# A change to a kernel

A Trainium2 kernel in raw Bass. Each change is traced through the code before it is run; then its result is given, and at the end why.

## The inputs

From the reference program:

~~~python
kernel_name = 'mk_cond_seq_d2_seqx_r4_d72e26'
~~~

The reference program's inputs, by name, type and shape:

~~~text
x: float32 [32, 256, 256]
cond_2048: float32 [32, 512]
mask_BxS_ff1: float32 [32, 256]
mask_BxS_ik0: int32 [32, 256]
L0_cond_norm_w: float32 [256]
L0_cond_norm_b: float32 [256]
L0_cond_q_w: float32 [256, 256]
L0_cond_q_b: float32 [256]
L0_cond_k_w: float32 [256, 256]
L0_cond_k_b: float32 [256]
L0_cond_v_w: float32 [256, 256]
L0_cond_v_b: float32 [256]
L0_cond_emb_w: float32 [512, 512]
L0_cond_emb_b: float32 [512]
L0_cond_sb_norm_w: float32 [256]
L0_cond_sb_norm_b: float32 [256]
L0_cond_out_w: float32 [256, 256]
L0_cond_out_b: float32 [256]
L1_cond_norm_scale: float32 [256]
L1_cond_norm_bias: float32 [256]
L1_cond_Wq: float32 [256, 256]
L1_cond_bq: float32 [256]
L1_cond_Wk: float32 [256, 256]
L1_cond_bk: float32 [256]
L1_cond_Wv: float32 [256, 256]
L1_cond_bv: float32 [256]
L1_cond_film_emb_W: float32 [512, 512]
L1_cond_film_emb_b: float32 [512]
L1_cond_film_norm_scale: float32 [256]
L1_cond_film_norm_bias: float32 [256]
L1_cond_film_out_W: float32 [256, 256]
L1_cond_film_out_b: float32 [256]
~~~

## The kernel

This version passes the check below. Parts that the changes do not touch are left out, as marked.

~~~python
from contextlib import ExitStack
import numpy as np
import concourse.bass as bass
from concourse import mybir
F32 = mybir.dt.float32
F32R = mybir.dt.float32r
I32 = mybir.dt.int32
ALU = mybir.AluOpType
ACT = mybir.ActivationFunctionType
AX = mybir.AxisListType
B = 32
T = 256
D = 256
H = 16
DH = 16
E = 512
EPS = 1e-5
NEG = -1.0e30
# ... lines 19 to 25 stand in the diff
EARLY = {(B + 1, 6): 0, (B + 2, 4): 1}
def ok(n):
    return 0 <= n < B
def landed(n, ring, copies=1):
    return 16 * copies * (n // ring + 1)
# ... lines 31 to 37 stand in the diff
    with ExitStack() as ctx:
        def sb(name, shape, dt=F32, scope=ctx):
            return scope.enter_context(nc.sbuf_tensor("sb_" + name, shape, dt))
        def sem(name):
            return ctx.enter_context(nc.semaphore(name))
        psT = [ctx.enter_context(nc.psum_tensor(f"psT{i}", [128, 1024], F32)) for i in range(2)]
        psMM = ctx.enter_context(nc.psum_tensor("psM", [128, 1024], F32))
        psM = [psMM[:, 512 * i:512 * i + 512] for i in range(2)]
        psY = ctx.enter_context(nc.psum_tensor("psY", [128, 512], F32))
        psX = ctx.enter_context(nc.psum_tensor("psX", [128, 512], F32))
        Woh = [sb(f"Woh{l}", [128, 2, D]) for l in range(2)]
        Wol = [sb(f"Wol{l}", [128, 2, D]) for l in range(2)]
        W0h, W0l = sb("W0h", [128, 3, 2, D]), sb("W0l", [128, 3, 2, D])
        W1h, W1l = sb("W1h", [128, 3, 2, D]), sb("W1l", [128, 3, 2, D])
        with ExitStack() as first:
            heads_of = [[sb(f"{c}s{i}", [128, 8, T], scope=first) for c in "QK"] for i in range(RING)]
            Qs, Ks = ([pair[w] for pair in heads_of] for w in range(2))
        later = [sb(f"v{i}", [128, 2, T]) for i in range(8 * RING)]
        Vp = [sb(f"Vp{i}", [128, 2, H, 17]) for i in range(RING)]
        ident = sb("ident", [128, 128])
        xt = [sb(f"xt{i}", [128, 2, D]) for i in range(2)]
        xn = sb("xn", [128, 2, D])
        xT = sb("xT", [128, 2, T])
        xT2 = sb("xT2", [128, 2, T])
        qp = [sb(f"qp{i}", [128, 2, 2, T]) for i in range(2)]
        yT = [sb(f"yT{i}", [128, 4, T]) for i in range(2)]
        yr = sb("yr", [128, 2, D])
        Yn = [sb(f"Yn{i}", [128, 2, D]) for i in range(2)]
        rb = sb("rb", [128, 5, D])
# ... lines 67 to 73 stand in the diff
        st = sb("st", [128, 4, 6])
        mv = sb("mv", [128, 4, 2])
        ve = sb("ve", [128, 4])
        rs = sb("rs", [128, 4])
# ... lines 78 to 82 left out
        bq = sb("bq", [128, 8])
        col = sb("col", [128, 2, 18])
        cT = sb("cT", [128, 4, B])
        FA = sb("FA", [128, 2, 2, B])
        FB = sb("FB", [128, 2, 2, B])
        kT = sb("kT", [128, 2, B])
        mT = sb("mT", [128, 2, B])
        diag = sb("diag", [128, 128])
        BD = sb("BD", [128, 4, 136])
# ... lines 92 to 96 left out
        xTl = [sb(f"xTl{i}", [128, 2, T]) for i in range(2)]
        with ExitStack() as first:
            EW = sb("EW", [128, 2, 4, 2 * D], scope=first)
        with ExitStack() as first:
            P = [sb(f"P{i}", [128, 1024], scope=first) for i in range(4)]
        last = [sb(f"w{i}", [128, 2, T]) for i in range(8)]
        with ExitStack() as first:
            W0 = sb("W0", [128, 3, 2, D], scope=first)
            W1 = sb("W1", [128, 3, 2, D], scope=first)
# ... lines 106 to 112 stand in the diff
        own = [sb(f"u{i}", [128, 2, T]) for i in range(13)]
        W = [[w[:, n, :, :] for n in range(3)] + [Wo[l][:, :, :]] for l, w in enumerate((W0, W1))]
        units = [u[:, :, :] for u in own + later + last]
# ... lines 116 to 129 left out
        ob = unit()
        R = [psT[0][:, 0:512], psT[0][:, 512:1024], psT[1][:, 0:512], psT[1][:, 512:1024],
             psM[0][:, :], psM[1][:, :], psY[:, :], psX[:, :]]
# ... lines 133 to 139 stand in the diff
        s_lw = [sem(f"s_lw{i}") for i in range(3)]
        s_qm, s_qf, s_hi, s_lo = (sem(f"s_{n}") for n in ("qm", "qf", "hi", "lo"))
        s_in = [[sem(f"s_{c}in{i}") for i in range(RING)] for c in "qk"]
        s_vm, s_v = sem("s_vm"), sem("s_v")
        s_sm, s_mx, s_cx, s_ct, s_cs = (sem(f"s_{n}") for n in ("sm", "mx", "cx", "ct", "cs"))
        s_cin = [sem(f"s_cin{i}") for i in range(2)]
        s_sT, s_ex, s_pv, s_ye, s_yt, s_yd, s_yr, s_y = (
            sem(f"s_{n}") for n in ("sT", "ex", "pv", "ye", "yt", "yd", "yr", "y"))
# ... lines 148 to 154 stand in the diff
        e_kr = [sem(f"e_kr{i}") for i in range(2)]
        e_out = sem("e_out")
        (e_f0, e_f1, e_o0, e_o1, e_tr, e_k, e_q, e_v, e_kt, e_qt, e_kv, e_y) = (
            sem(f"e_{n}") for n in ("f0", "f1", "o0", "o1", "tr", "k", "q", "v", "kt", "qt", "kv", "y"))
        (e_u0, e_u1, e_t0, e_t1, e_xn, e_xT, e_ke, e_kn, e_vk, e_qe, e_yn) = (
            sem(f"e_{n}") for n in ("u0", "u1", "t0", "t1", "xn", "xT", "ke", "kn", "vk", "qe", "yn"))
        (e_h0, e_h1, e_x1, e_st0, e_st1, e_xl, e_dq, e_mk, e_mq, e_bd, e_ken, e_yd, e_ob) = (
            sem(f"e_{n}") for n in ("h0", "h1", "x1", "st0", "st1", "xl", "dq", "mk", "mq", "bd", "ken", "yd",
                                    "ob"))
        e_xb, e_xo, e_rs0, e_rs1, e_qs = (sem(f"e_{n}") for n in ("xb", "xo", "rs0", "rs1", "qs"))
        e_hh0, e_hh1, e_hl0, e_hl1, e_kd, e_kb, s_wo = (
            sem(n) for n in ("e_hh0", "e_hh1", "e_hl0", "e_hl1", "e_kd", "e_kb", "s_wo"))
# ... lines 167 to 173 left out
            if t == 4:
                eng.wait_ge(s_pv, 4 * B)
        @block.sync
# ... lines 177 to 209 stand in the diff
                    sp.wait_ge(s_sT, 8 * (n - RING) + 8)
                dst, b = (Qs, Ks)[w][n % RING], s_in[w][n % RING]
                for r, part in enumerate(((0, 1, 0), (0, 0, 1))[w]):
                    sp.dma_start(dst[r:128:4, :, :], qp[w][:, part, :, :]).then_inc(b, 16)
                if w:
                    for o in range(2):
                        sp.dma_start(dst[64 * o + 7:64 * o + 64:32, :, :],
                                     md[n].rearrange("c (a t) -> c a t", a=1).to_broadcast([2, 8, T])).then_inc(b, 16)
                else:
                    sp.dma_start(dst[SHIFTS, :, :], zero[:, :]).then_inc(b, 16)
            def c_in(n):
                sp.wait_ge(s_cs, n + 1)
                sp.dma_start(Qs[n % RING][SHIFTS, :, :], ct[:, :]).then_inc(s_cin[n % 2], 16)
# ... lines 223 to 234 left out
            def second(t):
# ... lines 236 to 239 left out
                if ok(t - 1):
# ... lines 241 to 243 left out
                    sp.dma_start(kr[n % 2][:, 0, :], nd[n:n + 1, :].to_broadcast([128, T])).then_inc(e_kr[n % 2], 16)
# ... lines 245 to 248 left out
            for t in range(TURNS):
                if ok(t + 2):
                    sp.wait_ge(s_xn, t + 1)
# ... lines 252 to 263 stand in the diff
                        yload(n)
                for i in range(8):
                    if (t, i) in EARLY:
# ... lines 267 to 269 left out
            sp.wait_ge(e_out, 16 * B)
        @block.gpsimd
        def _(g):
# ... lines 273 to 284 stand in the diff
                    g.wait_ge(s_xn, n)
                k = slice(0, 2)
                g.tensor_scalar(ve[:, k], mv[:, k, 1], EPS, None, ALU.add).then_inc(s_rs, 1)
                g.wait_ge(s_rs, 3 * n + 1)
                g.tensor_tensor(rs[:, k], ve[:, k], ph[:, :], ALU.pow).then_inc(s_rs, 1)
                g.tensor_scalar(nm[:, k], mv[:, k, 0], -1.0, 0.0, ALU.mult, ALU.add).then_inc(s_rs, 1)
                g.wait_ge(s_rs, 3 * n + 3)
                if n >= 1:
                    g.wait_ge(s_xtr, n)
                for k in range(2):
                    ins = g.tensor_scalar(xn[:, k, :], xt[n % 2][:, k, :], nm[:, k:k + 1], rs[:, k:k + 1],
                                          ALU.add, ALU.mult)
                ins.then_inc(s_xn, 1)
            def ynorm(n):
# ... lines 299 to 302 left out
                g.tensor_scalar(ve[:, k], mv[:, k, 1], EPS, None, ALU.add).then_inc(s_yr, 1)
                g.wait_ge(s_yr, 3 * n + 1)
                g.tensor_tensor(rs[:, k], ve[:, k], ph[:, :], ALU.pow).then_inc(s_yr, 1)
                g.tensor_scalar(nm[:, k], mv[:, k, 0], -1.0, 0.0, ALU.mult, ALU.add).then_inc(s_yr, 1)
# ... lines 307 to 309 left out
                for k in range(2):
                    ins = g.tensor_scalar(Yn[n % 2][:, k, :], yr[:, k, :], nm[:, 2 + k:3 + k], rs[:, 2 + k:3 + k],
                                          ALU.add, ALU.mult)
                ins.then_inc(s_y, 1)
            def split(n, w):
                g.wait_ge(s_qf, 2 * n + w + 1)
                g.tensor_scalar(qp[w][:, 0, :, :].bitcast(F32R), qp[w][:, 1, :, :], 1.0, 0.0, ALU.mult, ALU.add)\
                    .then_inc(s_hi, 1)
                g.wait_ge(s_hi, 2 * n + w + 1)
                g.tensor_tensor(qp[w][:, 1, :, :].bitcast(F32R), qp[w][:, 1, :, :], qp[w][:, 0, :, :], ALU.subtract)\
                    .then_inc(s_lo, 1)
            def csplit(n):
# ... lines 322 to 326 left out
                g.tensor_scalar(hi.bitcast(F32R), c, 1.0, 0.0, ALU.mult, ALU.add).then_inc(s_cx, 1)
                g.wait_ge(s_cx, 2 * n + 1)
                g.tensor_tensor(lo.bitcast(F32R), c, hi, ALU.subtract).then_inc(s_cx, 1)
            g.wait_ge(p_pool, 3)
            xnorm(0)
            for i in range(RING):
# ... lines 333 to 341 stand in the diff
                g.tensor_tensor(xb[n % 2], xr[n % 3], ob0, ALU.add).then_inc(e_xb, 1)
            def rs_(n, l, used):
                k = slice(2 * l, 2 * l + 2)
# ... lines 345 to 347 left out
                g.tensor_scalar(ve[:, k], mv[:, k, 1], EPS, None, ALU.add).then_inc(e_rs[l], 1)
# ... lines 349 to 351 left out
                g.tensor_tensor(ve[:, k], mv[:, k, 0], rs[:, k], ALU.mult).then_inc(e_rs[l], 1)
                g.wait_ge(e_rs[l], 4 * n + 3)
                g.tensor_scalar(nm[:, k], ve[:, k], -1.0, None, ALU.mult).then_inc(e_rs[l], 1)
            def xo_(n):
                g.wait_ge(e_xn, n + 1)
                g.tensor_tensor(x1[n % 7], x1[n % 7], ob1, ALU.add).then_inc(e_xo, 1)
            def kb_(n):
# ... lines 359 to 361 left out
                g.tensor_tensor(kb[:, 0, :], kx[:, :], bq[:, 4:6], ALU.add).then_inc(e_kb, 1)
                g.wait_ge(e_kb, 2 * n + 1)
                g.tensor_tensor(kb[:, 1, :], bq[:, 4:6], kb[:, 0, :], ALU.subtract).then_inc(e_kb, 1)
            def ken_(n):
# ... lines 366 to 368 left out
                for i in range(2):
                    ins = g.tensor_scalar(ken[:, i, :], ke[:, i, :], kd2[:, i:i + 1], 1.0, ALU.mult, ALU.mult)
                ins.then_inc(e_ken, 1)
            def hl_(n):
# ... lines 373 to 375 left out
                g.tensor_tensor(hl[1][n % 2].bitcast(F32R), hb[1][n % 2], hh[1][n % 2], ALU.subtract).then_inc(e_hl1, 1)
            def qs_(n):
                g.wait_ge(e_mq, n + 1)
                q4 = tq[n % 2].rearrange("p k (h d) -> p (k h) d", d=DH)
                g.tensor_tensor(q4, q4, qm[:, :].rearrange("p (h a) -> p h a", a=1).to_broadcast([128, 2 * H, DH]),
                                ALU.add).then_inc(e_qs, 1)
# ... lines 382 to 398 left out
            for t in range(TURNS):
                for i in range(8):
# ... lines 401 to 404 left out
                    if i == 4 and ok(t):
                        split(t, 0)
                    if i == 5 and ok(t - 2):
# ... lines 408 to 419 stand in the diff
                                   ACT.Identity)
            ins.then_inc(p_act, 1)
            a.wait_ge(p_act, 1)
            def exps(t, i):
                n, g = stage(t, i, LAG_S)
                if ok(n):
# ... lines 426 to 429 left out
                    a.activation(P[G % 4][:, :], psT[G % 2][:, :], ACT.Exp).then_inc(s_ex, 1)
            def xturned(n):
# ... lines 432 to 434 left out
                a.activation(xT[:, :, :].bitcast(F32R), psX[:, :].rearrange("p (k t) -> p k t", k=2),
                             ACT.Identity).then_inc(s_xT, 1)
            def qk(n, w):
                a.wait_ge(s_qm, 2 * n + w + 1)
                if n >= 1:
                    a.wait_ge(s_in[w][(n - 1) % RING], landed(n - 1, RING, (4, 5)[w]))
                for o in range(2):
                    ins = a.activation(qp[w][:, 1, o, :], psX[:, T * o:T * o + T], ACT.Identity,
                                       bias=bq[:, 2 * w + o:2 * w + o + 1])
                ins.then_inc(s_qf, 1)
            def vmask(n):
                a.wait_ge(s_vm, n + 1)
                if n >= RING:
                    a.wait_ge(s_pv, 4 * (n - RING) + 4)
                for k in range(2):
                    ins = a.activation(Vp[n % RING][:, k, :, 0:16],
                                       psX[:, 256 * k:256 * k + 256].rearrange("p (h d) -> p h d", d=DH),
                                       ACT.Identity, scale=mT[:, k, n:n + 1])
                ins.then_inc(s_v, 1)
            def cturned(n):
# ... lines 455 to 457 left out
                a.activation(ct[:, :].bitcast(F32R), psY[0:64, 0:128], ACT.Identity).then_inc(s_cs, 1)
            def yturn(n, gr):
                a.wait_ge(s_pv, 4 * n + gr + 1)
                if n >= 2:
                    a.wait_ge(s_yt, 2 * n - 2)
# ... lines 463 to 468 stand in the diff
                    ins = a.activation(ub[l][n % 2][:, d, :], src[:, d, :], ACT.Identity,
                                       bias=FB[:, l, d, n:n + 1], scale=FA[:, l, d, n:n + 1])
                ins.then_inc(e_u[l], 1)
# ... lines 472 to 476 left out
            def xn_(n):
# ... lines 478 to 482 left out
                for i in range(2):
                    ins = a.activation(xn[:, i, :], x1[n % 7][:, i, :], ACT.Identity, bias=nm[:, i:i + 1],
                                       scale=rs[:, i:i + 1])
                ins.then_inc(e_xn, 1)
            def yn_(n):
# ... lines 488 to 490 left out
                for i in range(2):
                    ins = a.activation(yn[n % 2][:, i, :], yr[:, i, :], ACT.Identity, bias=nm[:, 2 + i:3 + i],
                                       scale=rs[:, 2 + i:3 + i])
                ins.then_inc(e_yn, 1)
            def xT_(n):
# ... lines 496 to 500 left out
                a.activation(xT1[n % 2].bitcast(F32R), r_tr, ACT.Identity).then_inc(e_xT, 1)
# ... lines 502 to 509 left out
            def vk_(n):
# ... lines 511 to 513 left out
                for i in range(2):
                    ins = a.activation(vk[n % 2][:, i, :], r_v[:, i, :], ACT.Identity, scale=kT[:, i, n:n + 1])
                ins.then_inc(e_vk, 1)
            def hh_(n, l):
# ... lines 518 to 520 left out
                a.activation(hh[l][n % 2].bitcast(F32R), hb[l][n % 2], ACT.Identity).then_inc(e_hh[l], 1)
# ... lines 522 to 526 left out
            def kn_(n):
# ... lines 528 to 530 left out
                a.activation(kn[n % 2], r_kt, ACT.Identity).then_inc(e_kn, 1)
            def second(t):
# ... lines 533 to 554 left out
                    xT_(t - 1)
                if ok(t - 5):
                    hh_(t - 5, 1)
# ... lines 558 to 584 stand in the diff
                    xturned(t)
                if i == 2 and ok(t - 4):
                    yturn(t - 4, 2)
# ... lines 588 to 608 left out
        def _(v):
            def stats(n, k):
                if k == 0:
                    v.wait_ge(s_x[n % 2], landed(n, 2))
                    if n >= 1:
                        v.wait_ge(s_xn, n)
                v.bn_stats(st[:, k, :], xt[n % 2][:, k, :]).then_inc(s_st, 1)
                v.wait_ge(s_st, 4 * n + 2 * k + 1)
                v.bn_aggr(mv[:, k, :], st[:, k, :]).then_inc(s_st, 1)
            stats(0, 0)
            stats(0, 1)
            v.wait_ge(s_ld[0], 16 * LOADS[0])
            v.tensor_scalar(mr3[:, :], irow[:, :], 1, None, ALU.is_equal).then_inc(p_mneg, 1)
            v.wait_ge(p_mneg, 1)
            v.tensor_scalar(keep[:, :], mr3[:, :], -1.0, 1.0, ALU.mult, ALU.add).then_inc(p_mneg, 1)
            v.wait_ge(p_mneg, 2)
            v.tensor_scalar(mr3[:, :], mr3[:, :], NEG, None, ALU.mult).then_inc(p_mneg, 1)
            v.tensor_scalar(mr2[:, :], mrow[:, :], -1.0, 1.0, ALU.mult, ALU.add).then_inc(p_ve, 1)
            v.wait_ge(p_ve, 1)
            v.tensor_scalar(mr2[:, :], mr2[:, :], -1000000.0, None, ALU.mult).then_inc(p_ve, 1)
            v.wait_ge(p_ve, 2)
# ... lines 630 to 675 stand in the diff
                    v.wait_ge(s_cx, 2 * n - 2)
                v.tensor_reduce(cm[n % 2][:, 4 * j:4 * j + 4], psMM[:, :].rearrange("p (k t) -> p k t", k=4),
                                AX.X, ALU.max, negate=True).then_inc(s_mx, 1)
            def xlow(n):
# ... lines 680 to 682 left out
                v.tensor_tensor(xT2[:, :, :].bitcast(F32R), psX[:, :].rearrange("p (k t) -> p k t", k=2),
                                xT[:, :, :], ALU.subtract).then_inc(s_xl, 1)
            def divide(n, k):
# ... lines 686 to 688 left out
                ps = psY[:, :].rearrange("p (h d) -> p h d", d=32)
                v.reciprocal(rd[:, :], ps[:, :, 16]).then_inc(s_yd, 1)
                v.wait_ge(s_yd, 8 * n + 4 * k + 1)
                v.tensor_tensor(yr[:, k, :].rearrange("p (h d) -> p h d", d=DH), ps[:, :, 0:16],
                                rd[:, :].rearrange("p (h a) -> p h a", a=1).to_broadcast([128, H, DH]),
                                ALU.mult).then_inc(s_yd, 1)
# ... lines 695 to 699 left out
            def h_(n, l):
# ... lines 701 to 703 left out
                v.scalar_tensor_tensor(hb[l][n % 2], th[l][n % 2], 1.0, ub[l][n % 2], ALU.add, ALU.mult)\
                    .then_inc(e_h[l], 1)
            def x1_(n):
# ... lines 707 to 710 left out
                v.tensor_tensor(x1[n % 7], r_o0, xb[n % 2], ALU.add).then_inc(e_x1, 1)
# ... lines 712 to 729 left out
            def xl_(n):
# ... lines 731 to 735 left out
                v.tensor_tensor(xTl[n % 2][:, :, :].bitcast(F32R), r_tr, xT1[n % 2], ALU.subtract).then_inc(e_xl, 1)
# ... lines 737 to 758 left out
            def yd_(n):
# ... lines 760 to 767 left out
                v.tensor_tensor(yr[:, :, :].rearrange("p i (f h e) -> p (i f) h e", f=2, e=DH),
                                ps[:, :, 0:128].rearrange("p c (h e) -> p c h e", e=DH),
                                rd2[:, :, :].rearrange("p c (h a) -> p c h a", a=1).to_broadcast([128, 4, 8, DH]),
                                ALU.mult).then_inc(e_yd, 1)
            def hl_(n):
# ... lines 773 to 775 left out
                v.tensor_tensor(hl[0][n % 2].bitcast(F32R), hb[0][n % 2], hh[0][n % 2], ALU.subtract).then_inc(e_hl0, 1)
            def ob_(n):
# ... lines 778 to 781 left out
                v.tensor_tensor(ob, r_o1, x1[n % 7], ALU.add).then_inc(e_ob, 1)
            def dq_(n):
# ... lines 784 to 786 left out
                v.tensor_tensor(tq[n % 2], r_q, qb1, ALU.add).then_inc(e_dq, 1)
            def mq_(n):
# ... lines 789 to 791 left out
                v.tensor_reduce(qm[:, :], tq[n % 2].rearrange("p k (h d) -> p (k h) d", d=DH), AX.X, ALU.max,
                                negate=True).then_inc(e_mq, 1)
            def second(t):
# ... lines 795 to 815 left out
                    ob_(t - 6)
                if ok(t - 1):
                    xl_(t - 1)
# ... lines 819 to 848 stand in the diff
                if i == 0 and ok(t - 5):
# ... lines 850 to 858 stand in the diff
                if i == 6 and ok(t - 4):
                    ystats(t - 4, 0)
            for t in range(TURNS):
# ... lines 862 to 868 left out
        def _(pe):
            def product(dst, lhs, rhs, o=None, r=None, last=True):
                def part(a, d, k):
                    return (a[:, d, :] if k is None else a[:, d, 128 * k:128 * k + 128]).bitcast(F32R)
                terms = [(a, b, d) for a, b in ((0, 1), (1, 0), (0, 0)) for d in range(2)]
                for m, (a, b, d) in enumerate(terms):
                    ins = pe.matmul(dst, part(lhs[a], d, o), part(rhs[b], d, r), start=(m == 0), stop=(last and m == 5))
                return ins
            def natural(dst, l, n):
                for i in range(2):
                    ins = product(dst[:, i, :], (hh[l][n % 2], hl[l][n % 2]), (Woh[l], Wol[l]), o=i)
                return ins
            def turned(dst, src):
                for a in range(2):
                    for b in range(2):
# ... lines 884 to 906 stand in the diff
            for n, src in enumerate((mrow, keep)):
                for k in range(2):
                    c = 2 * B * n + B * k
                    ins = pe.transpose(psX[:, c:c + B], src[:, 128 * k:128 * k + 128], ident[0:B, 0:B])
            ins.then_inc(p_pe, 1)
            pe.wait_ge(p_act, 1)
            def scores(n, g):
# ... lines 914 to 918 left out
                for m in range(2):
                    for o in range(2):
                        p, c = 64 * o, 512 * o + 256 * m
                        ins = pe.matmul(psT[G % 2][:, c:c + 256],
                                        Ks[n % RING][p:p + 64, g, 128 * m:128 * m + 128].bitcast(F32R),
                                        Qs[n % RING][p:p + 64, g, :].bitcast(F32R), start=True, stop=True)
                ins.then_inc(s_sT, 1)
            def rowmax(n, j):
                if j == 0:
                    pe.wait_ge(s_in[0][n % RING], landed(n, RING, 4))
                    pe.wait_ge(s_in[1][n % RING], landed(n, RING, 5))
                if 8 * n + j >= 1:
                    pe.wait_ge(s_mx, 8 * n + j)
                for k in range(2):
                    for o in range(2):
                        p = 64 * o
                        ins = pe.matmul(psM[o][:, 256 * k:256 * k + 256],
                                        Qs[n % RING][p:p + 64, j, 128 * k:128 * k + 128].bitcast(F32R),
                                        Ks[n % RING][p:p + 64, j, :].bitcast(F32R), start=True, stop=True)
                ins.then_inc(s_sm, 1)
            def values(n, gr):
# ... lines 940 to 946 left out
                elif gr == 2 and n >= 1:
                    pe.wait_ge(s_yd, 8 * n - 2)
                elif gr >= 1:
# ... lines 950 to 991 left out
            def vals(n):
                pe.wait_ge(s_qf, 2 * n + 2)
                for k in range(2):
                    dst = psX[:, 256 * k:256 * k + 256]
# ... lines 996 to 1016 left out
            def k_(n):
                if n == 0:
                    pe.wait_ge(s_yd, 8 * (B - 1) + 6)
                    pe.wait_ge(s_w1, 6)
# ... lines 1021 to 1074 left out
            def y_(n):
# ... lines 1076 to 1081 left out
                for i in range(2):
                    for f in range(2):
                        ins = pe.matmul(R[i][:, 256 * f:256 * f + 136], qe[n % 2][:, f, 128 * i:128 * i + 128],
                                        BD[:, 2 * (n % 2) + f, :], start=True, stop=True)
# ... lines 1086 to 1123 left out
                    f1_(t - 4)
                if ok(t - 2):
                    qt_(t - 2)
# ... lines 1127 to 1159 stand in the diff
                    scores(n, g)
# ... lines 1161 to 1166 stand in the diff
                    yturn(t - 5, 1)
                if i == 1 and ok(t - 4):
                    values(t - 4, 2)
# ... lines 1170 to 1194 left out
def by_d(arrays):
    return [np.moveaxis(np.asarray(a).reshape(*a.shape[:-1], 4, 2, 2, DH), (-3, -2, -1, -4), (-4, -3, -2, -1))
            .reshape(a.shape) for a in arrays]
def packed(inputs):
    w = [by_d(layer(inputs, 0, "q_w k_w")) + layer(inputs, 0, "v_w out_w"), layer(inputs, 1, "Wq Wk Wv film_out_W")]
    w = np.stack([np.stack([np.asarray(a).reshape(2, 128, D) for a in ws]) for ws in w])
    e = np.stack([np.asarray(layer(inputs, 0, "emb_w")[0]), np.asarray(layer(inputs, 1, "film_emb_W")[0])])
    c = [layer(inputs, 0, "norm_w norm_b") + by_d(layer(inputs, 0, "q_b k_b"))
# ... lines 1203 to 1208 stand in the diff
        "emb": np.ascontiguousarray(e.reshape(2, 4, 128, 2 * D).transpose(2, 0, 1, 3)),
        "cols": np.ascontiguousarray(c.transpose(2, 0, 1)),
# ... lines 1211 to 1216 stand in the diff
    from concourse.bass_utils import run_bass_kernel_spmd
    nc = bacc.Bacc("TRN2", target_bir_lowering=False, num_devices=1)
    given = {
        "x": inputs["x"], "cond": inputs["cond_2048"], "mask_f": inputs["mask_BxS_ff1"],
        "mask_i": inputs["mask_BxS_ik0"],
    }
    arrays, args = {}, []
    for name, a in (given | packed(inputs)).items():
        a = np.ascontiguousarray(a)
        arrays[f"in_{name}"] = a
        args.append(nc.dram_tensor(f"in_{name}", a.shape, mybir.dt.from_np(a.dtype), kind="ExternalInput").ap())
    args.append(nc.dram_tensor("out_0", (B, T, D), F32, kind="ExternalOutput").ap())
    kernel_body(nc, *args)
    r = run_bass_kernel_spmd(nc, [arrays], core_ids=[0])
    return r.results[0]["out_0"]
~~~

## The check

Each version is built for the chip and then run in the instruction-level simulator with its race detector on. The run must end, and the outputs must be finite and agree with the reference within bounds. A version can fail by a data race, a semaphore race, a deadlock, NaN or inf, wrong values, a read of memory that it has not written, or a refusal by the build. The simulator fills memory that was never written with NaN and refuses most reads of bytes that still belong to an earlier tile.

## Change 1, to the kernel above

~~~diff
--- before.py
+++ after.py
@@ -19,7 +19,7 @@
 RING = 4
 LAG_M = 13
 LAG_S = 26
-LOADS = (3, 2, 7)
+LOADS = (4, 2, 2, 5)
 SHIFTS, MASKS = slice(3, 128, 32), slice(7, 128, 32)
 TURNS = B + 5
 ROUNDS = B + 6
@@ -31,7 +31,7 @@
 def stage(t, i, lag):
     s = 8 * t + i - lag
     return s // 8, s % 8
-def kernel_body(nc, x, cond, mask_f, mask_i, weights, emb, cols, rows, ident_d, diag_d, out):
+def kernel_body(nc, x, cond, mask_f, mask_i, weights, emb, cols, rows, ident_d, diag_d, fill, out):
     md = nc.dram_tensor("mask_parts", (B, 2, T), F32, kind="Internal").ap()
     nd = nc.dram_tensor("key_mask", (B, T), F32, kind="Internal").ap()
     yd = nc.dram_tensor("y_normed", (B, 128, 2, D), F32, kind="Internal").ap()
@@ -67,7 +67,7 @@
         ob0, qb1, vb1, ob1 = (rb[:, r:r + 1, :].to_broadcast([128, 2, D]) for r in range(1, 5))
         vbx = sb("vbx", [128, D])
         c64 = sb("c64", [128, 128])
-        zero, one = (sb(n, [64, 128]) for n in ("zero", "one"))
+        zero = sb("zero", [64, 128])
         cm = [sb(f"cm{i}", [128, 2 * H]) for i in range(2)]
         cx = sb("cx", [128, 2, 2, 16])
         ct = sb("ct", [64, 128])
@@ -106,7 +106,9 @@
             Wo = [sb(f"Wo{l}", [128, 2, D], scope=first) for l in range(2)]
             cond_sb = sb("cond", [B, 2 * D], scope=first)
             tc = sb("tc", [128, 4, B], scope=first)
+            fr, ones = (sb(n, [32, 2, T], scope=first) for n in ("fr", "ones"))
             sc = sb("sc", [128, 2, 2, B], scope=first)
+            ev = sb("ev", [128, 2, 4, B], scope=first)
             mrow, mr2, mr3, keep = (sb(f"m{i}", [B, T], scope=first) for i in range(4))
             irow = sb("irow", [B, T], I32, scope=first)
             mp = sb("mp", [B, 2, T], scope=first)
@@ -133,7 +135,7 @@
         r_v, r_q, r_kt, r_f0, r_f1, r_k, r_tr = (
             R[b].rearrange("p (k t) -> p k t", k=2) for b in (0, 2, 3, 4, 5, 6, 7))
         r_qt, r_o0, r_kv, r_o1 = r_q, r_f1, r_k, r_f0
-        s_ld = [sem(f"s_ld{i}") for i in range(3)]
+        s_ld = [sem(f"s_ld{i}") for i in range(4)]
         s_x = [sem(f"s_x{i}") for i in range(2)]
         s_st, s_rs, s_xn, s_xtr, s_xT, s_xl = (sem(f"s_{n}") for n in ("st", "rs", "xn", "xtr", "xT", "xl"))
         s_w0, s_w1 = sem("s_w0"), sem("s_w1")
@@ -148,7 +150,7 @@
         s_yo = [sem(f"s_yo{i}") for i in range(2)]
         p_ve, p_pe, p_act, p_pool, p_mneg, p_film = (
             sem(f"p_{n}") for n in ("ve", "pe", "act", "pool", "mneg", "film"))
-        p_zero, p_ones, p_vb = sem("p_zero"), sem("p_ones"), sem("p_vb")
+        p_fill, p_vb = sem("p_fill"), sem("p_vb")
         s_md = sem("s_md")
         e_y0 = [sem(f"e_y0{i}") for i in range(3)]
         e_xr = [sem(f"e_xr{i}") for i in range(3)]
@@ -177,33 +179,38 @@
         def _(sp):
             def xload(n):
                 sp.dma_start(xt[n % 2][:, :, :], x[n].rearrange("(k p) d -> p k d", p=128)).then_inc(s_x[n % 2], 16)
+            def filled(i):
+                for w, tile in enumerate((Qs[i], Ks[i])):
+                    sp.dma_start(tile[3:128:4, :, :], ones[:, w:w + 1, :].to_broadcast([32, 8, T])).then_inc(p_fill, 16)
             xload(0)
             sp.dma_start(ident[:, :], ident_d).then_inc(s_ld[0], 16)
             sp.dma_start(mrow[:, :], mask_f).then_inc(s_ld[0], 16)
             sp.dma_start(irow[:, :], mask_i).then_inc(s_ld[0], 16)
+            sp.dma_start(fr[:, :, :], fill).then_inc(s_ld[0], 16)
             sp.dma_start(col[:, :, :], cols).then_inc(s_ld[1], 16)
-            for n in range(3):
+            for n in range(2):
                 sp.dma_start(W0[:, n, :, :], weights[:, 0, n]).then_inc(s_lw[n], 16)
+            xload(1)
+            sp.dma_start(W0[:, 2, :, :], weights[:, 0, 2]).then_inc(s_lw[2], 16)
             sp.dma_start(rb[:, 0, :], rows[0:1, :].to_broadcast([128, D])).then_inc(s_ld[1], 16)
-            xload(1)
+            sp.wait_ge(p_ve, 4)
+            sp.dma_start(md.rearrange("b c t -> b (c t)"), mp[:, :, :]).then_inc(s_md, 16)
+            sp.wait_ge(p_act, 1)
+            filled(0)
+            sp.wait_ge(s_lw[2], 16)
             sp.dma_start(cond_sb[:, :], cond).then_inc(s_ld[2], 16)
             sp.dma_start(EW[:, :, :, :], emb).then_inc(s_ld[2], 16)
-            sp.dma_start(W1[:, :, :, :], weights[:, 1, 0:3]).then_inc(s_ld[2], 16)
-            sp.dma_start(Wo[0][:, :, :], weights[:, 0, 3]).then_inc(s_ld[2], 16)
-            sp.dma_start(Wo[1][:, :, :], weights[:, 1, 3]).then_inc(s_ld[2], 16)
-            sp.dma_start(diag[:, :], diag_d).then_inc(s_ld[2], 16)
-            sp.dma_start(rb[:, 1:5, :], rows[1:5].rearrange("(a r) n -> a r n", a=1).to_broadcast([128, 4, D]))\
-                .then_inc(s_ld[2], 16)
-            sp.wait_ge(p_ve, 4)
-            sp.dma_start(md.rearrange("b c t -> b (c t)"), mp[:, :, :]).then_inc(s_md, 16)
-            sp.wait_ge(p_mneg, 3)
-            sp.dma_start(nd, mr3[:, :]).then_inc(s_md, 16)
-            for i in range(RING):
-                sp.wait_ge(p_zero, 2 * i + 2)
-                sp.dma_start(Qs[i][MASKS, :, :], one[:, :]).then_inc(p_ones, 16)
-                sp.dma_start(Ks[i][SHIFTS, :, :], one[:, :]).then_inc(p_ones, 16)
-            sp.wait_ge(s_md, 32)
-            sp.wait_ge(p_ones, 16 * 2 * RING)
+            sp.wait_ge(s_md, 16)
+            sp.wait_ge(p_pool, 3)
+            def others():
+                sp.dma_start(W1[:, :, :, :], weights[:, 1, 0:3]).then_inc(s_ld[3], 16)
+                sp.dma_start(diag[:, :], diag_d).then_inc(s_ld[3], 16)
+                sp.dma_start(rb[:, 1:5, :], rows[1:5].rearrange("(a r) n -> a r n", a=1).to_broadcast([128, 4, D]))\
+                    .then_inc(s_ld[3], 16)
+                for l in range(2):
+                    sp.dma_start(Wo[l][:, :, :], weights[:, l, 3]).then_inc(s_ld[3], 16)
+                sp.wait_ge(p_mneg, 3)
+                sp.dma_start(nd, mr3[:, :]).then_inc(s_md, 16)
             def parts(n, w):
                 sp.wait_ge(s_lo, 2 * n + w + 1)
                 if n >= RING:
@@ -252,12 +259,20 @@
                     xload(t + 2)
                 if ok(t - 5):
                     ystore(t - 5)
+                if t < RING:
+                    sp.wait_ge(p_fill, 32 * t + 32)
                 if ok(t):
                     parts(t, 0)
                 if ok(t - 2):
                     c_in(t - 2)
                 if ok(t):
                     parts(t, 1)
+                if t + 1 < RING:
+                    filled(t + 1)
+                if t == 0:
+                    others()
+                if t == 2:
+                    sp.wait_ge(s_md, 32)
                 if t == B:
                     for n in range(2):
                         load(n)
@@ -273,12 +288,7 @@
             g.memset(ph[:, :], -0.5).then_inc(p_pool, 1)
             g.wait_ge(p_pool, 1)
             g.memset(c64[:, :], 1.0 / 64).then_inc(p_pool, 1)
-            g.memset(zero[:, :], 0.0)
-            g.memset(one[:, :], 1.0).then_inc(p_pool, 1)
-            def cleared(i):
-                for tile in (Qs[i], Ks[i]):
-                    g.memset(tile[:, :, :], 0.0).then_inc(p_zero, 1)
-            cleared(0)
+            g.memset(zero[:, :], 0.0).then_inc(p_pool, 1)
             def xnorm(n):
                 g.wait_ge(s_st, 4 * n + 4)
                 if n >= 1:
@@ -333,9 +343,9 @@
                 ins = g.memset(Vp[i][:, :, :, 16:17], 1.0)
             ins.then_inc(p_pool, 1)
             g.wait_ge(p_pool, 4)
-            for i in range(1, RING):
-                cleared(i)
             def xb_(n):
+                if n == 0:
+                    g.wait_ge(s_ld[3], 16 * LOADS[3])
                 g.wait_ge(e_xr[n % 3], landed(n, 3))
                 if n >= 2:
                     g.wait_ge(e_x1, n - 1)
@@ -408,12 +418,16 @@
                         csplit(t - 2)
                     if i == 6 and ok(t):
                         split(t, 1)
-                    if i == 7 and ok(t + 1):
+                    if (t, i) == (0, 2):
+                        xnorm(1)
+                    if i == 7 and t >= 1 and ok(t + 1):
                         xnorm(t + 1)
             for t in range(len(EARLY), ROUNDS):
                 second(t)
         @block.scalar
         def _(a):
+            a.wait_ge(s_ld[0], 16 * LOADS[0])
+            a.activation(ones[:, :, :].bitcast(F32R), fr[:, :, :], ACT.Identity)
             a.wait_ge(p_pe, 1)
             for k, dst in enumerate((mT, kT)):
                 ins = a.activation(dst[:, :, :], psX[:, 2 * B * k:2 * B * k + 2 * B].rearrange("p (k b) -> p k b", k=2),
@@ -463,6 +477,8 @@
                 a.activation(yT[n % 2][:, gr, :], psY[:, 0:T], ACT.Identity).then_inc(s_ye, 1)
             def u_(n, l, src):
                 a.wait_ge(e_f[l], n + 1)
+                if n == 0:
+                    a.wait_ge(p_film, 22)
                 if n >= 2:
                     a.wait_ge(e_h[l], n - 1)
                 for d in range(2):
@@ -558,27 +574,30 @@
                 if ok(t - 4):
                     u_(t - 4, 1, r_f1)
             def slot(t, i):
-                if (t, i) == (0, 2):
-                    a.wait_ge(p_pe, 2)
+                if (t, i) in ((0, 2), (0, 4)):
+                    a.wait_ge(p_pe, 1 + i // 2)
                     a.wait_ge(s_ld[1], 16 * LOADS[1])
-                    for c in range(4):
+                    for c in range(i - 2, i):
                         ins = a.activation(bq[:, c:c + 1], psM[0][:, c:c + 1], ACT.Identity,
                                            bias=col[:, 0, 4 + c:5 + c])
                     ins.then_inc(p_act, 1)
-                    a.wait_ge(p_act, 2)
-                if (t, i) == (0, 7):
-                    a.wait_ge(p_pe, 3)
+                    a.wait_ge(p_act, 1 + i // 2)
+                if (t, i) == (1, 2):
+                    a.wait_ge(p_pe, 5)
                     a.activation(tc[:, :, :], psM[1][:, 0:4 * B].rearrange("p (k b) -> p k b", k=4), ACT.Tanh,
                                  scale=0.5).then_inc(p_act, 1)
-                if (t, i) == (1, 3):
-                    a.wait_ge(p_pe, 4)
+                if (t, i) == (2, 2):
+                    a.wait_ge(p_pe, 6)
                     for o in range(2):
-                        a.activation(bq[:, 4 + o:5 + o], psM[0][:, 4 + o:5 + o], ACT.Identity,
+                        a.activation(bq[:, 4 + o:5 + o], psT[1][:, 256 + o:257 + o], ACT.Identity,
                                      bias=col[:, 1, 6 + o:7 + o])
-                        ins = a.activation(bq[:, 6 + o:7 + o], psM[0][:, 6 + o:7 + o], ACT.Identity,
+                        ins = a.activation(bq[:, 6 + o:7 + o], psT[1][:, 258 + o:259 + o], ACT.Identity,
                                            bias=col[:, 1, 16 + o:17 + o])
                     ins.then_inc(p_act, 1)
-                    a.wait_ge(p_act, 4)
+                if (t, i) == (2, 6):
+                    a.wait_ge(p_pe, 7)
+                    a.activation(ev[:, :, :, :], psT[0][:, 0:8 * B].rearrange("p (l o b) -> p l o b", l=2, o=4),
+                                 ACT.Identity).then_inc(p_act, 1)
                 if i == 0 and ok(t - 4):
                     yturn(t - 4, 1)
                 if i == 1 and ok(t):
@@ -630,46 +649,56 @@
             v.tensor_copy(mp[:, 0, :].bitcast(F32R), mr2[:, :]).then_inc(p_ve, 1)
             v.wait_ge(p_ve, 3)
             v.tensor_tensor(mp[:, 1, :].bitcast(F32R), mr2[:, :], mp[:, 0, :], ALU.subtract).then_inc(p_ve, 1)
-            def scaled(l, n, wh, wl, done):
-                for k in range(2):
-                    ins = v.tensor_scalar(wh[:, n, k, :].bitcast(F32R), W[l][n][:, k, :], col[:, l, k:k + 1], None, ALU.mult)
-                ins.then_inc(done, 1)
-                v.wait_ge(done, 2 * n + 1)
-                for k in range(2):
-                    ins = v.scalar_tensor_tensor(wl[:, n, k, :].bitcast(F32R), W[l][n][:, k, :], col[:, l, k:k + 1],
-                                                 wh[:, n, k, :], ALU.mult, ALU.subtract)
-                ins.then_inc(done, 1)
-            v.wait_ge(s_ld[1], 16 * LOADS[1])
-            for n in range(3):
+            def scaled(l, n, part):
+                wh, wl, scaled_of = ((W0h, W0l, s_w0), (W1h, W1l, s_w1))[l]
+                if part == 0:
+                    for k in range(2):
+                        ins = v.tensor_scalar(wh[:, n, k, :].bitcast(F32R), W[l][n][:, k, :], col[:, l, k:k + 1], None,
+                                              ALU.mult)
+                else:
+                    v.wait_ge(scaled_of, 2 * n + 1)
+                    for k in range(2):
+                        ins = v.scalar_tensor_tensor(wl[:, n, k, :].bitcast(F32R), W[l][n][:, k, :], col[:, l, k:k + 1],
+                                                     wh[:, n, k, :], ALU.mult, ALU.subtract)
+                ins.then_inc(scaled_of, 1)
+            def first_weight(n):
                 v.wait_ge(s_lw[n], 16)
-                scaled(0, n, W0h, W0l, s_w0)
-            def film():
-                v.wait_ge(p_pe, 5)
-                e_ = psT[0][:, 0:8 * B].rearrange("p (l o b) -> p l o b", l=2, o=4)
-                pairs = [(l, d) for l in range(2) for d in range(2)]
-                for l, d in pairs:
-                    v.tensor_scalar(sc[:, l, d, :], e_[:, l, d, :], col[:, l, 8 + d:9 + d], 1.0, ALU.add, ALU.add)\
-                        .then_inc(p_film, 1)
-                v.wait_ge(p_film, 6)
-                for l, d in pairs:
-                    v.tensor_scalar(FA[:, l, d, :], sc[:, l, d, :], col[:, l, 12 + d:13 + d], 0.5, ALU.mult, ALU.mult)\
-                        .then_inc(p_film, 1)
-                    v.scalar_tensor_tensor(FB[:, l, d, :], sc[:, l, d, :], col[:, l, 14 + d:15 + d],
-                                           e_[:, l, 2 + d, :], ALU.mult, ALU.add).then_inc(p_film, 1)
-                v.wait_ge(p_film, 14)
-                for l, d in pairs:
-                    v.tensor_scalar(FB[:, l, d, :], FB[:, l, d, :], col[:, l, 10 + d:11 + d], 0.5, ALU.add, ALU.mult)\
-                        .then_inc(p_film, 1)
-                v.wait_ge(s_ld[2], 16 * LOADS[2])
-                for k in range(4):
-                    v.tensor_copy(BD[:, k, 128:136], diag[:, 0:128].rearrange("p (h e) -> p h e", e=DH)[:, :, 0])\
-                        .then_inc(p_film, 1)
-                v.wait_ge(p_film, 22)
-                for l in range(2):
+                scaled(0, n, 0)
+                scaled(0, n, 1)
+            def out_weight(l, part):
+                if part == 0:
                     v.tensor_copy(Woh[l][:, :, :].bitcast(F32R), Wo[l][:, :, :]).then_inc(s_wo, 1)
+                else:
                     v.wait_ge(s_wo, 2 * l + 1)
                     v.tensor_tensor(Wol[l][:, :, :].bitcast(F32R), Wo[l][:, :, :], Woh[l][:, :, :], ALU.subtract)\
                         .then_inc(s_wo, 1)
+            v.wait_ge(s_ld[1], 16 * LOADS[1])
+            first_weight(0)
+            def film(step):
+                if step == 0:
+                    v.wait_ge(p_act, 6)
+                    for l in range(2):
+                        for d in range(2):
+                            v.tensor_scalar(sc[:, l, d, :], ev[:, l, d, :], col[:, l, 8 + d:9 + d], 1.0, ALU.add,
+                                            ALU.add).then_inc(p_film, 1)
+                    v.wait_ge(p_film, 6)
+                elif step < 3:
+                    l = step - 1
+                    for d in range(2):
+                        v.tensor_scalar(FA[:, l, d, :], sc[:, l, d, :], col[:, l, 12 + d:13 + d], 0.5, ALU.mult,
+                                        ALU.mult).then_inc(p_film, 1)
+                        v.scalar_tensor_tensor(FB[:, l, d, :], sc[:, l, d, :], col[:, l, 14 + d:15 + d],
+                                               ev[:, l, 2 + d, :], ALU.mult, ALU.add).then_inc(p_film, 1)
+                else:
+                    v.wait_ge(p_film, 14)
+                    for l in range(2):
+                        for d in range(2):
+                            v.tensor_scalar(FB[:, l, d, :], FB[:, l, d, :], col[:, l, 10 + d:11 + d], 0.5, ALU.add,
+                                            ALU.mult).then_inc(p_film, 1)
+                    v.wait_ge(s_ld[3], 16 * LOADS[3])
+                    for k in range(4):
+                        v.tensor_copy(BD[:, k, 128:136], diag[:, 0:128].rearrange("p (h e) -> p h e", e=DH)[:, :, 0])\
+                            .then_inc(p_film, 1)
             def reduce(n, j):
                 v.wait_ge(s_sm, 8 * n + j + 1)
                 if n >= 2 and j == 0:
@@ -819,30 +848,31 @@
                 if ok(t - 3):
                     yd_(t - 3)
             def slot(t, i):
-                if (t, i) == (0, 2):
-                    v.wait_ge(p_pe, 2)
+                if (t, i) == (0, 6):
+                    v.wait_ge(p_pe, 4)
                     v.tensor_tensor(rb[:, 0, :], rb[:, 0, :], psY[:, 0:256], ALU.add).then_inc(p_vb, 1)
                     v.wait_ge(p_vb, 1)
                     v.tensor_copy(vbx[:, :].bitcast(F32R), rb[:, 0, :]).then_inc(p_vb, 1)
                     v.wait_ge(p_vb, 2)
                     v.tensor_tensor(vbx[64:128, :].bitcast(F32R), rb[64:128, 0, :], vbx[64:128, :], ALU.subtract)\
                         .then_inc(p_vb, 1)
-                if (t, i) == (1, 0):
-                    v.wait_ge(p_act, 3)
+                if (t, i) == (1, 2):
+                    v.wait_ge(p_act, 4)
                     v.scalar_tensor_tensor(cT[:, :, :], tc[:, :, :], 1.0,
                                            psM[1][:, 0:4 * B].rearrange("p (k b) -> p k b", k=4),
                                            ALU.add, ALU.mult).then_inc(p_film, 1)
                     v.wait_ge(p_film, 1)
                     v.tensor_scalar(cT[:, :, :], cT[:, :, :], 0.5, None, ALU.mult).then_inc(p_film, 1)
-                if (t, i) == (1, 4):
-                    v.wait_ge(p_pe, 4)
-                    v.tensor_tensor(rb[:, 2, :], rb[:, 2, :], psY[:, 256:512], ALU.add)
-                    v.tensor_tensor(rb[:, 3, :], rb[:, 3, :], psT[1][:, 0:256], ALU.add).then_inc(p_ve, 1)
-                    v.wait_ge(p_ve, 5)
-                if (t, i) == (1, 7):
-                    film()
-                if t == 2 and i in (1, 3, 5):
-                    scaled(1, i // 2, W1h, W1l, s_w1)
+                if (t, i) == (2, 2):
+                    v.wait_ge(p_pe, 6)
+                    v.tensor_tensor(rb[:, 2, :], rb[:, 2, :], psT[1][:, 0:256], ALU.add)
+                    v.tensor_tensor(rb[:, 3, :], rb[:, 3, :], psT[1][:, 512:768], ALU.add).then_inc(p_ve, 1)
+                if t == 5 and i % 2 == 1:
+                    film(i // 2)
+                if t in (6, 7, 8) and i in (1, 5):
+                    scaled(1, t - 6, i // 4)
+                if t in (9, 10) and i in (1, 5):
+                    out_weight(t - 9, i // 4)
                 n, j = stage(t, i, LAG_M)
                 if ok(n):
                     reduce(n, j)
@@ -850,9 +880,14 @@
                     divide(t - 5, 1)
                 if i == 1 and ok(t):
                     xlow(t)
+                if (t, i) == (0, 1):
+                    stats(1, 0)
+                    stats(1, 1)
+                    first_weight(1)
+                    first_weight(2)
                 if i == 2 and ok(t - 5):
                     ystats(t - 5, 1)
-                if i in (3, 5) and ok(t + 1):
+                if i in (3, 5) and t >= 1 and ok(t + 1):
                     stats(t + 1, i // 2 - 1)
                 if i == 4 and ok(t - 4):
                     divide(t - 4, 0)
@@ -884,23 +919,21 @@
                         ins = pe.transpose(dst[:, a, 128 * b:128 * b + 128], src[b][:, 128 * a:128 * a + 128],
                                            ident[:, :])
                 return ins
-            def through(cols_of, rows_of):
-                for n, l, w in cols_of:
-                    for o in range(2):
-                        for k in range(2):
-                            pe.matmul(psM[0][:, 2 * n + o:2 * n + o + 1], W[l][w][:, k, 128 * o:128 * o + 128],
-                                      col[:, l, 2 + k:3 + k], start=(k == 0), stop=(k == 1))
-                for dst, l, w in rows_of:
+            def column(dst, l, w):
+                for o in range(2):
                     for k in range(2):
-                        ins = pe.matmul(dst, col[:, l, 2 + k:3 + k].to_broadcast([128, 128]), W[l][w][:, k, :],
-                                        start=(k == 0), stop=(k == 1))
+                        ins = pe.matmul(dst[:, o:o + 1], W[l][w][:, k, 128 * o:128 * o + 128],
+                                        col[:, l, 2 + k:3 + k], start=(k == 0), stop=(k == 1))
                 return ins
-            def embed(l):
-                for o in range(4):
-                    c = B * (4 * l + o)
-                    for k in range(4):
-                        ins = pe.matmul(psT[0][:, c:c + B], EW[:, l, k, 128 * o:128 * o + 128], cT[:, k, :],
-                                        start=(k == 0), stop=(k == 3))
+            def row(dst, l, w):
+                for k in range(2):
+                    ins = pe.matmul(dst, col[:, l, 2 + k:3 + k].to_broadcast([128, 128]), W[l][w][:, k, :],
+                                    start=(k == 0), stop=(k == 1))
+                return ins
+            def embed(c):
+                for k in range(4):
+                    ins = pe.matmul(psT[0][:, B * c:B * c + B], EW[:, c // 4, k, 128 * (c % 4):128 * (c % 4) + 128],
+                                    cT[:, k, :], start=(k == 0), stop=(k == 3))
                 return ins
             pe.wait_ge(s_ld[0], 16 * LOADS[0])
             pe.wait_ge(p_mneg, 2)
@@ -1127,33 +1160,29 @@
             def slot(t, i):
                 if (t, i) == (0, 1):
                     pe.wait_ge(s_ld[1], 16 * LOADS[1])
-                    for n in range(3):
-                        pe.wait_ge(s_lw[n], 16)
-                    through(((0, 0, 0), (1, 0, 1)), ((psY[:, 0:256], 0, 2),)).then_inc(p_pe, 1)
+                if t == 0 and i in (1, 3):
+                    pe.wait_ge(s_lw[i // 2], 16)
+                    column(psM[0][:, i - 1:i + 1], 0, i // 2).then_inc(p_pe, 1)
+                if (t, i) == (0, 5):
+                    pe.wait_ge(s_lw[2], 16)
+                    row(psY[:, 0:256], 0, 2).then_inc(p_pe, 1)
                 if t == 0 and i in (2, 4, 6):
                     pe.wait_ge(s_w0, i)
                 if (t, i) == (0, 6):
                     pe.wait_ge(p_vb, 3)
                     pe.wait_ge(p_pool, 2)
-                if (t, i) == (0, 7):
+                if (t, i) == (1, 1):
                     pe.wait_ge(s_ld[2], 16 * LOADS[2])
                     for k in range(4):
                         ins = pe.transpose(psM[1][:, B * k:B * k + B], cond_sb[:, 128 * k:128 * k + 128],
                                            ident[0:B, 0:B])
                     ins.then_inc(p_pe, 1)
-                if (t, i) == (1, 2):
-                    pe.wait_ge(p_act, 2)
-                    through(((2, 1, 1), (3, 1, 2)), ((psY[:, 256:512], 1, 0), (psT[1][:, 0:256], 1, 2))).then_inc(p_pe, 1)
                 if (t, i) == (1, 5):
+                    pe.wait_ge(p_act, 4)
                     pe.wait_ge(p_film, 2)
-                    embed(0)
-                    pe.wait_ge(p_act, 4)
-                if (t, i) == (1, 6):
-                    embed(1).then_inc(p_pe, 1)
-                if (t, i) == (2, 0):
+                if (t, i) == (3, 2):
+                    pe.wait_ge(p_act, 6)
                     pe.wait_ge(p_ve, 5)
-                if (t, i) == (3, 2):
-                    pe.wait_ge(p_film, 22)
                     pe.wait_ge(p_pool, 4)
                 n, g = stage(t, i, LAG_S)
                 if ok(n):
@@ -1161,6 +1190,16 @@
                 n, j = stage(t, i, LAG_M)
                 if ok(n):
                     rowmax(n, j)
+                if 13 <= 8 * t + i < 21:
+                    ins = embed(8 * t + i - 13)
+                    if (t, i) == (2, 4):
+                        ins.then_inc(p_pe, 1)
+                if (t, i) == (2, 1):
+                    pe.wait_ge(s_ld[3], 16 * LOADS[3])
+                    column(psT[1][:, 256:258], 1, 1)
+                    column(psT[1][:, 258:260], 1, 2)
+                    row(psT[1][:, 0:256], 1, 0)
+                    row(psT[1][:, 512:768], 1, 2).then_inc(p_pe, 1)
                 if i == 0 and ok(t):
                     xturn(t)
                 if i == 0 and ok(t - 5):
@@ -1203,6 +1242,8 @@
          + layer(inputs, 0, "emb_b sb_norm_w sb_norm_b v_b"),
          layer(inputs, 1, "norm_scale norm_bias bq bk film_emb_b film_norm_scale film_norm_bias bv")]
     c = np.stack([np.concatenate([np.asarray(a).reshape(-1, 128) for a in cs]) for cs in c])
+    fill = np.zeros((2, 16, 2, T), np.float32)
+    fill[:, 1::8, 0] = fill[:, 0::8, 1] = 1.0
     r = np.stack([np.asarray(a) for a in layer(inputs, 0, "v_b out_b") + layer(inputs, 1, "bq bv film_out_b")])
     return {
         "weights": np.ascontiguousarray(w.transpose(3, 0, 1, 2, 4)),
@@ -1211,6 +1252,7 @@
         "rows": r,
         "ident": np.eye(128, dtype=np.float32),
         "diag": np.kron(np.eye(128 // DH, dtype=np.float32), np.ones((DH, DH), np.float32)),
+        "fill": fill.reshape(32, 2, T),
     }
 def kernel(**inputs):
     import concourse.bacc as bacc
~~~

### Trace

1. Hunks in order.
- `LOADS` becomes (4, 2, 2, 5); new input `fill`; `one` removed; new scoped tiles `fr`, `ones` [32,2,T] and `ev`; fourth `s_ld`; `p_fill` replaces `p_zero`, `p_ones`.
- Sync: `filled(i)` writes rows 3:128:4 of `Qs[i]`, `Ks[i]` from `ones`; loads reordered; `others()` at t=0; `s_md` waits split into 16 and 32.
- GpSimd: `cleared` removed; `xb_` waits `s_ld[3]`; `xnorm(1)` at (0,2).
- ScalarE: writes `ones`; `u_` waits `p_film` 22; `bq` written at (0,2), (0,4), (2,2); Tanh at (1,2); `ev` from `psT[0]` at (2,6).
- VectorE: `scaled`, `film`, `out_weight` split into parts at t=5..10; `stats(1,·)` at (0,1); `rb` updates moved.
- TensorE: `column`, `row`, `embed(c)`; layer-1 products go to `psT[1]`; waits at (3,2) changed.
- Host: `fill` array.

2. Load counts. `s_ld[0]`: `ident`, `mrow`, `irow`, `fr` = 4. `s_ld[1]`: `col`, `rb[:,0]` = 2. `s_ld[2]`: `cond_sb`, `EW` = 2. `s_ld[3]`: `W1`, `diag`, `rb[:,1:5]`, two `Wo` = 5. Every wait asks for the full count.

3. Counters. `p_pe`: masks 1, column (0,1) 2, column (0,3) 3, row (0,5) 4, `cond` transpose 5, (2,1) group 6, embed end (2,4) 7. ScalarE waits `1 + i // 2` = 2 and 3, then 5, 6, 7; VectorE waits 4 and 6. `p_act`: 1, 2, 3, Tanh 4, (2,2) 5, `ev` 6. `p_film`: `cT` 2, +4 = 6, +8 = 14, +4 = 18, +4 = 22. `s_w1` reaches 6 at t=8, with `2 * n + 1` waits 1, 3, 5. Each counter has one incrementing engine and each wait names the intended producer.

4. `fill` values. Reshaped row r = 16a + b maps to partition 3 + 4r. Q gets 1.0 at r = 1, 9, 17, 25, partitions 7, 39, 71, 103 = `MASKS`. K gets 1.0 at r = 0, 8, 16, 24, partitions 3, 35, 67, 99 = `SHIFTS`. `parts` writes rows 0, 1, 2 mod 4, so `filled` covers exactly what the removed memsets still had to supply. `ones` is written before the activation carrying `p_act` 1, and `sp.wait_ge(p_act, 1)` precedes `filled(0)`.

5. `p_fill`. Is `32 * t + 32` met by mixed DMAs? `filled(t + 1)` is issued only after the wait for `filled(t)` has passed, so at t=0..3 the targets 32, 64, 96, 128 equal everything issued. The overwrites of `Qs[SHIFTS]` and the K mask rows in `parts(t, ·)` follow that wait. TensorE reaches the filled rows through `s_in`, whose DMAs are issued after it. `s_md` 16 is waited before `nd` is issued; 32 at t=2 precedes the second phase.

6. Deadlock at the start. `filled(0)` needs `p_act` 1, from `p_pe` 1, from `s_ld[0]` and `p_mneg` 2, none dependent on later sync work. `xnorm(1)` at (0,2) waits `s_st` 8 (VectorE (0,1), after `xlow(0)`) and `s_xtr` 1. `split(0,0)` follows. `s_w0` 4 and 6 come from VectorE (0,1). `s_ld[3]` is issued at the end of sync t=0 and needed by TensorE at (2,1); `rowmax(0,·)` needs only `parts(0,·)`. No cycle appears.

7. `psM[0]` during t=0. Could `column` at (0,3), writing columns 2:4, overlap the ScalarE read at (0,2) in the same bank? `qk(0,0)` on ScalarE follows that read, and `s_qf` orders the next `psX` product, but whether TensorE's (0,3) waits for it is a matter of position: `column` stands at the top of slot (0,3). At the top of (0,2) TensorE waits `s_w0` 2 only. The Q product at (0,2) waits on VectorE and ScalarE's (0,1) work, not on `p_act` 2. ScalarE reads `psM[0][:, 0:2]` at the top of its (0,2) after `p_pe` 2, while TensorE can go through (0,2) and issue `column(psM[0][:, 2:4], 0, 1)` after `s_lw[1]` alone. No printed line waits for `p_act` 2 on TensorE: the old `pe.wait_ge(p_act, 2)` was removed, and the first `p_act` wait is at (1,5). The Trainium skill, page PSUM — Partial Sum Buffer, states that two engines on one bank and quadrant collide even at different columns. The slots of the Q and K products are in lines left out; no printed line orders this pair.

8. `psY` at (0,5), (0,6). VectorE reads after `p_pe` 4, and TensorE waits `p_vb` 3 at (0,6). `p_vb` needs `first_weight(2)` earlier on VectorE, which is satisfied. Closed by those two waits.

9. `psM[1]`. The transpose at (1,1) is read by Tanh and the `cT` op; `rowmax(0,0)` at s=13, (1,5), follows `p_act` 4 and `p_film` 2. VectorE reads after `p_act` 4, so the two readers do not overlap. `p_act` 4 also covers the `psM[0]` reads before `rowmax`.

10. `psT[1]` after (2,1). Bank 0 of `psT[1]` holds columns 0:512. ScalarE at (2,2) waits `p_pe` 6 and reads `psT[1][:, 256:260]`. VectorE at (2,2) waits `p_pe` 6 and reads `psT[1][:, 0:256]`, the same bank, all partitions. Both are released by the same increment. In the passing code ScalarE read `psM[0]` while VectorE read `psY` and `psT[1]`, different banks. Does anything order the two now? VectorE has no `p_act` 5 wait, ScalarE no `p_ve` 5 wait. VectorE's (2,1) holds `reduce(0,4)` and `xlow(2)`; `xlow` depends on `xturned(2)` at ScalarE (2,1), which precedes ScalarE's read. ScalarE's work before (2,2) depends on nothing from VectorE's (2,2). The same page says read against read in one bank and quadrant also raises the collision. The pair is unordered on every schedule.

11. `psT[0]` and `ev`. `embed(c)` runs c = 0..7 at s = 13..20, groups in disjoint columns, each closed before the next `start`. The read waits `p_pe` 7. `scores(0,0)` at (3,2) waits `p_act` 6 and `p_ve` 5, which covers both `psT` tiles.

12. Scoped tiles and aliasing. `fr`, `ones`, `ev` add 2048 + 2048 + 1024 bytes to a scope whose bytes `own` reuses: scope 6144·2 + 2048·2 + 2048 + 512 + 4096 + 512 + 1024 + 4·1024 + 1024 + 2048 = 31744 bytes against 13·2048 = 26624, and `one` frees 512. The full total cannot be formed. `W1`, `Wo`, `ev` are now read up to t=10, well before second-phase loads at t = B, which are chained through `s_xn` on sync. `s_wo` consumers are in lines left out.

13. Removed waits. ScalarE's `p_act` 4 self-wait and VectorE's `p_ve` 5 self-wait are gone; `bq[:,4:8]` and `rb[:,2]` are read in the second phase, and TensorE's (3,2) waits carry the order onward.

14. Weighing. Counts, fill values and liveness close. The ScalarE and VectorE reads of bank 0 of `psT[1]` at (2,2) are unordered on printed lines alone; the `psM[0]` write against read in t=0 comes earlier but could be closed by omitted waits. Either is a PSUM bank conflict, so a data race is forecast, with a pass possible only if the detector tracks bytes and not banks.

Verdict before the run: it fails with a data race (chance of passing: 36 in 100).

### Result

The version failed with a data race.

~~~text
PsumBankConflict: PSUM bank conflict (core 0): PE WRITE(psM) and the earlier Activation READ(psM) both use PSUM bank 4, partitions 0-31, and nothing orders them: the earlier instruction is Activation instruction #6 and engine PE is only synchronized with Activation instructions through #4.
Prior Instruction I-3230 : ACT Activation out=[dt.float32@sb_bq_set+1:[[8, 128], [1, 1]]] in=[dt.float32@psM_set+1:[[1024, 128], [1, 1]], dt.float32@sb_col_set+5:[[36, 128], [1, 1]], 1, 0] func=ActivationFunctionType.Identity  update:S[p_act]++1
Current Instruction I-9957 :  PE Matmult wait:S[s_lw1]>=16 out=[dt.float32@psM_set+2:[[1024, 128], [1, 1]]] in=[dt.float32@sb_col_set+2:[[36, 128], [1, 1]], dt.float32@sb_W0_set+512:[[1536, 128], [1, 128]]] start_tensor_calc=True stop_tensor_calc=False tile_size=(128, 128) tile_position=(0, 0) 
~~~

## Trying a fix

Step 7 found this pair: PE's `column` at (0,3), released by `s_lw1` alone, writes column 2 of `psM`, bank 4, which Activation #6, feeding `bq` at (0,2), still reads. A repair needs `p_act` 2 before that write. Step 10's unordered readers of `psT[1]` need `p_act` 5 on VectorE.

~~~diff
--- before.py
+++ after.py
@@ -866,4 +866,5 @@
                 if (t, i) == (2, 2):
                     v.wait_ge(p_pe, 6)
+                    v.wait_ge(p_act, 5)
                     v.tensor_tensor(rb[:, 2, :], rb[:, 2, :], psT[1][:, 0:256], ALU.add)
                     v.tensor_tensor(rb[:, 3, :], rb[:, 3, :], psT[1][:, 512:768], ALU.add).then_inc(p_ve, 1)
@@ -1163,4 +1164,5 @@
                 if t == 0 and i in (1, 3):
                     pe.wait_ge(s_lw[i // 2], 16)
+                    pe.wait_ge(p_act, 1 + i // 2)
                     column(psM[0][:, i - 1:i + 1], 0, i // 2).then_inc(p_pe, 1)
                 if (t, i) == (0, 5):
~~~

At (0,3) TensorE now waits for `p_act` 2, which ScalarE gives after both reads of `psM[0]`; `p_act` 1 at (0,1) has already been waited for. At (2,2) VectorE starts after `p_act` 5, so the two readers of `psT[1]` are apart. Neither awaited ScalarE step needs anything later on the waiting engine, so no cycle appears. The remaining risk is a second fault in the moved prologue or in the left-out second phase. Chance of passing: 80 in 100.

The patched version passed the check.

The pass confirms that the wait for `p_act` 2 closes the reported pair. No run tested the `p_act` 5 hunk alone, so it is not proven that the check needed it. The patch cures by order and keeps the change, but gives up overlap: `column` at (0,3) waits for the `bq` reads, and the add from `psT[1][:, 512:768]`, in another bank, waits too. The patched version was not run on a chip.

## Why change 1 failed

The rule is in the Trainium skill, page PSUM — Partial Sum Buffer: two engines must not use one bank and quadrant at once, even at different columns.

In the original kernel `through` wrote all four columns before `p_pe` 2, and the next write to `psM[0]` stood behind `pe.wait_ge(p_act, 2)`.

A chip would be harmed whenever the accesses overlap: that page reports status 1004 and wrong data for colliding reads (not run).

The trace in hindsight. Step 7 decided it, though step 14 leaned on step 10's pair, which no run shows: the patched version orders it with `p_act` 5 before any run reached it. Step 7 placed the Q product from left-out lines; the message settles that no omitted wait orders the `psM[0]` pair, and that the detector judges this pair by bank, not by bytes.

Step 6: "`rowmax(0,·)` needs only `parts(0,·)`" is false; it also waits `s_mx` ≥ j for j ≥ 1 and follows the `p_act` 4 and `p_film` 2 waits at (1,5).

Step 7: "the first `p_act` wait is at (1,5)" is false; TensorE waits `p_act` 1 after the mask transposes, and (1,5) holds the first wait above 1.

Step 12's 31744 and 26624 recount correctly.

To carry over. When one PSUM producer group is split into parts that are consumed separately, or results are moved to free columns of a PSUM tile, list per bank and quadrant every engine's access and find the waits that order each pair on different engines. Disjoint columns of one bank and quadrant do not separate them.
